# A change to a kernel

A Trainium2 kernel in raw Bass. Each change is traced through the code before it is run; then its result is given, and at the end why.

## The inputs

From the reference program:

~~~python
kernel_name = 'mk_vit_tower_d2_tok_img4096_r4_d197e6'
~~~

The reference program's inputs, by name, type and shape:

~~~text
x: float32 [32, 64, 64, 2]
L0_tok_A_abslog: float32 [64, 64]
L0_tok_A_phase: float32 [64, 64]
L0_attn_Wq: float32 [1024, 1024]
L0_attn_Wk: float32 [1024, 1024]
L0_attn_Wv: float32 [1024, 1024]
L0_attn_Wo: float32 [1024, 1024]
L0_ffn_w_idx: int32 [1024, 1024]
L0_ffn_absmax: float32 [16384]
L0_ffn_bias: float32 [1024]
L1_attn_W_in: float32 [4096, 1024]
L1_attn_conv_w: float32 [2048, 4]
L1_attn_conv_b: float32 [2048]
L1_attn_Wx: float32 [96, 2048]
L1_attn_dt_ln_w: float32 [64]
L1_attn_b_ln_w: float32 [16]
L1_attn_c_ln_w: float32 [16]
L1_attn_Wdt: float32 [2048, 64]
L1_attn_dt_bias: float32 [2048]
L1_attn_A: float32 [2048, 16]
L1_attn_D_param: float32 [2048]
L1_attn_W_out: float32 [1024, 2048]
L1_ffn_W_base: float32 [1024, 1024]
L1_ffn_b_base: float32 [1024]
L1_ffn_W_router: float32 [8, 1024]
L1_ffn_A: float32 [8, 16, 1024]
L1_ffn_B: float32 [8, 1024, 16]
~~~

## The kernel

This version passes the check below. Parts that the changes do not touch are left out, as marked.

~~~python
from contextlib import ExitStack
import numpy as np
import concourse.bass as bass
from concourse import mybir
F32 = mybir.dt.float32
F32R = mybir.dt.float32r
BF16 = mybir.dt.bfloat16
I32 = mybir.dt.int32
ALU = mybir.AluOpType
ACT = mybir.ActivationFunctionType
AXX = mybir.AxisListType.X
P = 128
NSEQ, S, E = 32, 64, 1024
NMODE = 64
KC = E // P
NB = 8
NBLK = NSEQ // NB
T = NB * S
DI = 2048
DC = DI // P
NST, RDT, TAPS = 16, 64, 4
PRM = RDT + 2 * NST
# ... lines 23 to 29 left out
QKV0, WO0, FFN0, WIN0, GATE0, WOUT0, LA0, LB0, BASE0, NSTRIP = 0, 24, 32, 40, 56, 72, 88, 89, 90, 98
RAW = 2
SPL = 4
AHEAD = 3
# ... lines 34 to 120 left out
class Own:
    def __init__(self, eng, sem, start=0):
        self.eng, self.sem, self.start, self.n = eng, sem, start, 0
    def link(self, ins):
        self.n += 1
        ins.then_inc(self.sem, 1)
        self.eng.wait_ge(self.sem, self.start + self.n)
def tower(nc, ins, out, nblk=NBLK, stop=9):
    with ExitStack() as ctx:
        def sem(name):
            return ctx.enter_context(nc.semaphore(name))
        def sb(name, shape, dt=F32, c=ctx):
            return c.enter_context(nc.sbuf_tensor("sb_" + name, shape, dt))
# ... lines 134 to 141 left out
        bias = sb("bias", [P, KC, 2])
        lnw = sb("lnw", [P, 1])
        def C(name, a=0, n=None):
            c0, w = CCOL[name]
            return cst[:, c0 + a:c0 + (w if n is None else a + n)]
        with ExitStack() as c:
# ... lines 148 to 162 left out
            with ExitStack() as c2:
                etab = sb("etab", [P, S, 32], F32, c2)
                etabs = sb("etabs", [P, S, 12], F32, c2)
                wrk = sb("wrk", [P, 2, S, 32], F32, c2)
                xin = sb("xin", [P, 2, S, NSEQ], F32, c2)
            with ExitStack() as c2:
                low = sb("low", [P, 2, FG, 4, 32], F32, c2)
                low_im = sb("low_im", [P, FG, 4, 32], F32, c2)
                high_ = sb("high", [P, 2, 2, FG, NBLK, KC, NB], F32, c2)
        xs = sb("xs", [P, T])
        hs = xs
        with ExitStack() as c:
            cb_lo = sb("cb_lo", [P, 2, NB, 4, S], F32, c)
        h = sb("h", [P, KC, T])
        raw = sb("raw", [P, RAW, KC, P])
        wh = sb("wh", [P, SPL, KC, P], F32R)
        wl = sb("wl", [P, SPL, KC, P], F32R)
        u = sb("u", [P, DC, T])
        with ExitStack() as c:
            ah = sb("ah", [P, KC, T], F32R, c)
            al = sb("al", [P, KC, T], F32R, c)
            xc = sb("xc", [P, KC, T], F32, c)
            xh = sb("xh", [P, KC, T], F32R, c)
            xl = sb("xl", [P, KC, T], F32R, c)
            rstd = sb("rstd", [P, T], F32, c)
            rcos = sb("rcos", [P, NB, S], F32, c)
            rsin = sb("rsin", [P, NB, S], F32, c)
            with ExitStack() as c2:
                qc = sb("qc", [P, T], F32, c2)
                qs = sb("qs", [P, T], F32, c2)
                kc = sb("kc", [P, T], F32, c2)
                ks = sb("ks", [P, T], F32, c2)
                vf = sb("vf", [P, T], F32, c2)
                vT = sb("vT", [P, T], F32, c2)
                sm = sb("sm", [P, NB, S], F32, c2)
                pT = sb("pT", [P, T], F32, c2)
# ... lines 199 to 208 stand in the diff
            wT = sb("wT", [P, T], F32, c)
# ... lines 210 to 215 stand in the diff
            xsh = sb("xsh", [P, T], F32R, c)
            xsl = sb("xsl", [P, T], F32R, c)
            pick = sb("pick", [P, NST, P], F32R, c)
        with ExitStack() as c:
            cb_hi = sb("cb_hi", [P, 2, NB, 4, S], F32, c)
            dgB = sb("dgB", [P, XT, NQ, 2, 4, 32], F32, c)
            wst = sb("wst", [P, RING, NB, 4, S], F32, c)
            twin = sb("twin", [P, 2, T], F32, c)
            gin = sb("gin", [P, 2, T], F32, c)
            dA = sb("dA", [P, RING, NB, 4, S], F32, c)
# ... lines 226 to 231 left out
        with ExitStack() as c:
# ... lines 233 to 235 left out
        psg = ctx.enter_context(nc.psum_tensor("psg", [P, 4, 512], F32))
        psx = ctx.enter_context(nc.psum_tensor("psx", [P, 4, 512], F32))
# ... lines 238 to 246 left out
        s_h0 = sem("s_h0")
# ... lines 248 to 253 left out
        s_diag, s_keep = sem("s_diag"), sem("s_keep")
        s_dqa = [sem(f"s_dqa{n}") for n in range(2)]
        s_raw = [sem(f"s_raw{n}") for n in range(RAW)]
        s_wh, s_wl, s_strip = sem("s_wh"), sem("s_wl"), sem("s_strip")
# ... lines 258 to 260 left out
        s_mean, s_xc, s_sq, s_squ = sem("s_mean"), sem("s_xc"), sem("s_sq"), sem("s_squ")
# ... lines 262 to 272 left out
        s_prm, s_prms, s_prmA, s_xs = sem("s_prm"), sem("s_prms"), sem("s_prmA"), sem("s_xs")
# ... lines 274 to 280 left out
        s_own = {n: sem(f"s_own_{n}") for n in ("norm", "soft", "conv", "scale", "prm", "sp", "y", "route")}
# ... lines 282 to 287 left out
        s_rout, s_w16, s_wTm, s_wT, s_hw, s_hwh, s_hwl = (sem(n) for n in (
# ... lines 289 to 293 left out
        CR_STRIP, CR_WL, CR_UPD, CR_CONV, CR_U, CR_GT = 1, 2, 4, 4, 2, 4
# ... lines 295 to 303 left out
        def slot(b, i):
            return (b * NSTRIP + i) % SPL
# ... lines 306 to 320 left out
        def _(sp):
# ... lines 322 to 333 left out
            for dst, src in ((wxT[:, :, :], ins["wx"]),
                             (a_sb[:, :], ins["a"]), (wr[:, :, :], ins["wr"]), (conv[:, :, :], ins["conv"]),
                             (bias[:, :, :], ins["bias"]), (lnw[0:PRM, :], ins["lnw"])):
# ... lines 337 to 349 left out
            def strips(b, i0, n4, src, s0):
                with loop(sp, n4) as jj:
                    for q in range(4):
                        i = i0 + q
                        sp.wait_ge(s_wl, b * NSTRIP + jj * 4 + (i - RAW) + 1 + CR_WL)
                        sp.dma_start(raw[:, i % RAW, :, :].rearrange("p k c -> p (k c)"), src[jj * 4 + (s0 + q)]
                                     ).then_inc(s_raw[i % RAW], 16)
            def first_strips(b, i0=0, i1=4):
                for i in range(i0, i1):
                    sp.wait_ge(s_wl, b * NSTRIP + i - RAW + 1 + CR_WL)
                    sp.dma_start(raw[:, i % RAW, :, :].rearrange("p k c -> p (k c)"), ins["w"][i]
                                 ).then_inc(s_raw[i % RAW], 16)
            for b in range(nblk):
                if stop >= 2:
                    if b == 0:
# ... lines 365 to 373 stand in the diff
                    strips(b, FFN0, 2, w_ffn, 0)
                if stop >= 4:
                    strips(b, WIN0, 4, ins["w"], WIN0 - KC)
                    sp.wait_ge(s_upd, b * UPDS + 16 + CR_UPD)
# ... lines 378 to 382 left out
                    for i in range(WOUT0, WOUT0 + 4):
                        sp.wait_ge(s_wl, b * NSTRIP + i - RAW + 1 + CR_WL)
# ... lines 385 to 396 left out
                            sp.wait_ge(s_dm, b * DC + m + 1 + CR_DM)
                            sp.dma_start(wdt[:, q, :], ins["wdt"][m + 2]).then_inc(s_wdt[q], 16)
                    sp.wait_ge(s_p, b * DC * G + DC * G)
                    settle(sp)
# ... lines 401 to 406 stand in the diff
                    for i in range(LA0, NSTRIP):
                        sp.wait_ge(s_wl, b * NSTRIP + i - RAW + 1 + CR_WL)
                        sp.dma_start(raw[:, i % RAW, :, :].rearrange("p k c -> p (k c)"), ins["w"][i - KC]
                                     ).then_inc(s_raw[i % RAW], 16)
                if b + 1 < nblk:
                    first_strips(b + 1)
# ... lines 413 to 420 left out
        def _(pool):
            pool.sem_inc(s_out, 16)
            def split(b, i0, jj=0):
                i = b * NSTRIP + jj * 4 + i0
                pool.wait_ge(s_wh, i + 1)
                pool.tensor_tensor(rest(b, i0), raw[:, i0 % RAW, :, :],
                                   high(b, i0).bitcast(F32), ALU.subtract).then_inc(s_wl, 1)
            def splits(b, i0, i1):
                for i in range(i0, i1):
                    split(b, i)
            def split_loop(b, i0, n4):
                with loop(pool, n4) as jj:
                    for q in range(4):
                        split(b, i0 + q, jj)
            pool.sem_inc(s_wl, CR_WL)
# ... lines 436 to 461 left out
        def _(act):
            A = act.activation
            act.sem_inc(s_strip, CR_STRIP)
# ... lines 465 to 474 left out
            def masks(i):
# ... lines 476 to 481 left out
                for j in range(BY_ACT[i]):
# ... lines 483 to 485 left out
                    A(away[:, at % 2, :, :], dqf[:, q, :, :], ACT.Abs, bias=C("minus", BY_DVE[i] + j, 1)).then_inc(s_away, 1)
# ... lines 487 to 489 left out
                    A(mka[:, at % RING_ACT, :, :], away[:, at % 2, :, :], ACT.Relu, bias=C("one"), scale=-1.0).then_inc(s_mka, 1)
            def copies(g):
                for n in range(4 * g, 4 * g + 4):
                    act.wait_ge(s_filt, n + 1)
                    A(hT[:, :, :, :, 2 * n:2 * n + 2].rearrange("p b k c e -> p (b k c) e"),
                      psg[:, n % 4, :].rearrange("p (e x) -> p x e", e=2), ACT.Copy).then_inc(s_hT, 1)
# ... lines 496 to 498 left out
            A(tab[:, 0, :, :], tab[:, 0, :, :], ACT.Sin, bias=0.0).then_inc(s_tabA, 1)
            masks(2)
            act.wait_ge(s_tab, TAB_SIN[1])
            A(tab[:, 1, :, :], tab[:, 1, :, :], ACT.Sin, bias=0.0).then_inc(s_tabA, 1)
            masks(3)
            act.wait_ge(s_tab, TAB_SIN[2])
            A(tabs[:, :, :, :], tabs[:, :, :, :], ACT.Sin, bias=0.0).then_inc(s_tabA, 1)
# ... lines 506 to 509 left out
            A(etab[:, :, :], etab[:, :, :], ACT.Exp).then_inc(s_tabA, 1)
            A(etabs[:, :, :], etabs[:, :, :], ACT.Exp).then_inc(s_tabA, 1)
            A(gco[:, 2, :], mode[:, 0, :], ACT.Exp).then_inc(s_tabA, 1)
# ... lines 513 to 518 left out
            def split(b, i0, jj=0):
                act.wait_ge(s_raw[i0 % RAW], 16 * (b * (NSTRIP // RAW) + strip_use(i0, jj, RAW) + 1))
                if b or i0 >= SPL:
                    act.wait_ge(s_strip, strip_done(b, jj * 4 + (i0 - SPL)))
                A(high(b, i0), raw[:, i0 % RAW, :, :], ACT.Copy).then_inc(s_wh, 1)
            def norm(b, L):
                for k in range(KC):
                    act.wait_ge(s_xc, b * LNU + L * KC + k + 1)
# ... lines 527 to 535 stand in the diff
                own = Own(act, s_act, b * U_ACT + min(L, 3) + L // 3)
                own.link(A(tA[:, :], psx[:, 1, :], ACT.Ln, bias=C("eps_ln")))
                A(tB[:, :], tA[:, :], ACT.Exp, scale=-0.5).then_inc(s_r0, 1)
            def mean_copy(b):
                act.wait_ge(s_fm, b + 1)
                A(tA[:, :], psx[:, 0, :], ACT.Copy).then_inc(s_fmc, 1)
            U_ACT = 4 + 1
            act.wait_ge(s_cst, 16 * 6)
            for b in range(nblk):
                act.preload_act_table_set(LN_EXP)
# ... lines 546 to 554 stand in the diff
                            A(sm[:, :, :], sm[:, :, :], ACT.Exp, scale=0.125).then_inc(s_exp, 1)
                        if j < KC:
                            split(b, 3 * j + 3)
                        if j >= 1:
# ... lines 559 to 561 left out
                            A(pT[:, :], psg[:, 3, :], ACT.Copy).then_inc(s_ptc, 1)
                        if j < KC:
                            split(b, 3 * j + 4)
                        if j >= 1:
                            act.wait_ge(s_ao, b * KC + j)
                            if b == 0 and j == 1:
                                act.wait_ge(s_keep, 32)
                            A(ah[:, j - 1, :], ao[:, :, :].rearrange("p b s -> p (b s)"), ACT.Copy).then_inc(s_ah, 1)
                        if j < KC:
                            split(b, 3 * j + 5)
# ... lines 572 to 574 left out
                            A(vf[:, :], psg[:, 2, :], ACT.Copy).then_inc(s_v, 1)
                    with loop(act, 2) as jj:
                        for q in range(4):
                            if stop >= 3:
                                split(b, WO0 + AHEAD + q, jj)
                            elif q < 1:
                                pass
                    if stop == 2:
                        for i in range(WO0 + AHEAD, FFN0):
                            split(b, i)
                if stop >= 3:
                    norm(b, 1)
                    if stop >= 4:
                        with loop(act, 2) as jj:
                            for q in range(4):
                                split(b, FFN0 + AHEAD + q, jj)
                    else:
                        for i in range(FFN0 + AHEAD, WIN0):
# ... lines 593 to 598 stand in the diff
                            split(b, WIN0 + AHEAD + q, jj)
                            act.wait_ge(s_conv, b * DC + m + 1 + CR_CONV)
                            A(u[:, bass.ds(m, 1), :].rearrange("p o t -> p (o t)"),
                              cv[:, q % 2, :, :].rearrange("p b s -> p (b s)"), ACT.Silu,
                              bias=conv[:, bass.ds(m, 1), TAPS:TAPS + 1].rearrange("p o t -> p (o t)")).then_inc(s_u, 1)
                    def soft(m):
                        x = psg[:, 2, :]
# ... lines 606 to 609 left out
                        A(spt[:, 0, :], x, ACT.Abs, bias=dt_bias).then_inc(s_sp, 1)
                        A(dlt[:, m % 2, :], x, ACT.Relu, bias=dt_bias).then_inc(s_sp, 1)
                        act.wait_ge(s_sp, at + 2)
                        A(x, spt[:, 0, :], ACT.Exp, scale=-1.0).then_inc(s_sp, 1)
                        act.wait_ge(s_sp, at + 3)
                        A(spt[:, 1, :], x, ACT.Identity, bias=C("one")).then_inc(s_sp1, 1)
                        act.wait_ge(s_sp1, b * DC + m + 1)
                        A(spt[:, 0, :], spt[:, 1, :], ACT.Ln).then_inc(s_sp2, 1)
                    def settled(m):
                        act.wait_ge(s_dlt, b * DC + m + 1 + CR_DLT)
                        A(dlt[:, m % 2, :], psg[:, 2, :], ACT.Copy).then_inc(s_dlc, 1)
                    def transposed(m):
# ... lines 622 to 624 left out
                        A(duT[:, m % 2, :], psg[:, 3, :], ACT.Copy).then_inc(s_duT, 1)
                    def diagonal(m):
                        act.wait_ge(s_y, b * DC + m - 1 + CR_Y)
                        A(dgD[:, m % 2, :], C("ident"), ACT.Copy, scale=conv[:, m, TAPS + 2:TAPS + 3]).then_inc(s_dgD, 1)
                    def parts(m):
# ... lines 630 to 632 left out
                        for r in range(2):
                            ins_ = A(twin[:, r, :], psg[:, r, :], ACT.Copy)
                        ins_.then_inc(s_part, 1)
                    def decay(m, k):
# ... lines 637 to 639 left out
                        for n in range(4):
                            ins_ = A(dA[:, (m * NQ + k) % RING, :, n, 1:S], dlt[:, m % 2, :].rearrange("p (b s) -> p b s", b=NB)[:, :, 1:S],
                                     ACT.Exp, scale=a_sb[:, m * NST + 4 * k + n:m * NST + 4 * k + n + 1])
                        ins_.then_inc(s_dA, 1)
                    def prm_square():
                        act.wait_ge(s_prm, 2 * b + 1)
                        A(sq[0:PRM, 0, :], psx[0:PRM, 0, :], ACT.Square).then_inc(s_prms, 1)
# ... lines 647 to 654 stand in the diff
                    def spread_even(k):
                        act.wait_ge(s_hst, 16 * b + 16)
                        for n in (4 * k, 4 * k + 2):
                            act.wait_ge(s_bcm, b * NST + n + 1)
                            A((cb_lo, cb_hi)[n // 8][:, n // 4 % 2, :, n % 4, :],
                              psx[:, n % 4, :].rearrange("p (b s) -> p b s", b=NB), ACT.Copy).then_inc(s_bc[0], 1)
                    for m in range(DC):
                        split(b, GATE0 + AHEAD + m)
                        act.wait_ge(s_gr, b * DC + m + 1)
                        act.wait_ge(s_gst[m % 2], b * 16 * (DC // 2) + m // 2 * 16 + 16)
                        A(gt[:, m % 2, :], psg[:, m % 2, :], ACT.Silu).then_inc(s_gt, 1)
# ... lines 666 to 668 left out
                        if m == 0:
                            A(pick[0:PRM, :, :], C("ident", RDT + NST, NST)[0:PRM, :].unsqueeze(2).to_broadcast([PRM, NST, P]),
# ... lines 671 to 703 left out
                            transposed(m + 1)
                            decay(m + 1, 1)
                            diagonal(m + 1)
                    parts(DC - 1)
# ... lines 708 to 728 stand in the diff
            mm = pe.matmul
            pe.wait_ge(s_mode, 80)
            pe.wait_ge(s_diag, 16)
            def dequant(i):
# ... lines 733 to 735 left out
                def codes(n, mask, first, last):
                    for part in range(PART0[n], PART0[n + 1]):
                        for r in range(2):
                            ins_ = mm(psx[64 * r:64 * r + 64, q, :], dg[:, part, :].bitcast(BF16), mask[:, r, :],
# ... lines 740 to 749 left out
            def filters(g):
                pe.wait_ge(s_px, g + 1)
                for n in range(FG // 2):
# ... lines 753 to 755 left out
                    for e in range(2):
                        for part in range(2):
                            ins_ = mm(psg[:, at % 4, 256 * e:256 * e + 256], low[:, g % 2, 2 * n + e, :, :].rearrange("p a b -> p (a b)"),
# ... lines 759 to 762 left out
                dequant(i)
            for g in range(S // FG):
                filters(g)
                for i in LATE[g]:
# ... lines 767 to 773 stand in the diff
                for w_, x_ in ((wh, X), (wl, X), (wh, Xl)):
                    for k in range(KC):
# ... lines 776 to 781 stand in the diff
            def normed(b, L):
                return (lambda k: pe.wait_ge(s_xh, b * LNU + L * KC + k + 1),
                        lambda k: pe.wait_ge(s_xl, b * LNU + L * KC + k + 1))
            def over_tiles(bank, weights, x, k):
                for c in range(4):
                    ins_ = mm(psx[32 * c:32 * c + 32, bank, :], weights(k + c), x(k + c), start=(k == 0), stop=(k == 4))
                return ins_
# ... lines 789 to 795 stand in the diff
            def pair_of(b, i0, banks, X, Xl, ready):
                def highs(k):
                    ready[0](k)
                    for s in range(2):
                        for n, w_ in enumerate((wh, wl)):
                            mm(psg[:, banks[s], :], w_[:, slot(b, i0 + s), k, :], X[:, k, :], start=(k == 0 and n == 0), stop=False)
                def lows(s, ks):
                    for k in ks:
                        ready[1](k)
                        ins_ = mm(psg[:, banks[s], :], wh[:, slot(b, i0 + s), k, :], Xl[:, k, :], start=False, stop=(k == KC - 1))
                        if k == KC - 1:
                            ins_.then_inc(s_strip, 1)
                for s in range(2):
                    pe.wait_ge(s_wl, b * NSTRIP + i0 + s + 1 + CR_WL)
                return highs, lows
            def strip_pair(b, i0, banks, X, Xl, ready, L):
                highs, lows = pair_of(b, i0, banks, X, Xl, ready)
# ... lines 813 to 819 left out
            def strip_over_two(b, i0, jj, bank, X, Xl, ready):
                for s in range(2):
                    pe.wait_ge(s_wl, b * NSTRIP + jj * 4 + i0 + s + 1 + CR_WL)
                    for k in range(KC):
                        ready[0](k + KC * s)
                        for n, w_ in enumerate((wh, wl)):
                            mm(psg[:, bank, :], w_[:, slot(b, i0 + s), k, :], X[:, k + KC * s, :],
                               start=(k == 0 and n == 0 and s == 0), stop=False)
                for s in range(2):
# ... lines 829 to 832 left out
                    ins_.then_inc(s_strip, 1)
# ... lines 834 to 839 left out
                    ins_ = over_tiles(0, lambda n: C("over32"), lambda n: block_in(b, n), k)
                ins_.then_inc(s_fm, 1)
            def mean_fold(b):
                pe.wait_ge(s_fmc, b + 1)
                mm(psx[:, 0, :], C("mean"), tA[:, :], start=True, stop=True).then_inc(s_mean, 1)
            def norm(b, L):
                pe.wait_ge(s_hs, (3 * b + L) * (KC + 1))
                mm(psx[:, 0, :], C("mean"), hs[:, :], start=True, stop=True).then_inc(s_mean, 1)
            def upd(b, n):
                pe.wait_ge(s_upd, b * UPDS + n + CR_UPD)
# ... lines 850 to 857 left out
            for b in range(nblk):
                if stop >= 2:
# ... lines 860 to 862 left out
                    def turned(j):
                        pe.wait_ge(s_prob, b * KC + j)
                        for t in range(4):
                            ins_ = pe.transpose(psg[:, 3, t * P:(t + 1) * P],
                                                sm[:, 2 * t:2 * t + 2, :].rearrange("p b s -> p (b s)"), C("ident"))
                        ins_.then_inc(s_ptm, 1)
                    def weighted(j):
                        pe.wait_ge(s_ptc, b * KC + j)
                        settle(pe)
                        for par in range(2):
                            for bb in range(par, NB, 2):
                                for e in range(2):
                                    r0 = 64 * par
                                    ins_ = mm(psx[64 * e:64 * e + 64, 2 + par, bb * S:(bb + 1) * S],
                                              vf[r0:r0 + 64, (bb // 2) * P + 64 * e:(bb // 2) * P + 64 * e + 64],
                                              pT[r0:r0 + 64, (bb // 2) * P + 64 * e:(bb // 2) * P + 64 * e + 64],
                                              start=True, stop=True)
                        ins_.then_inc(s_pv, 1)
                    def logits(j):
# ... lines 882 to 885 left out
                        for e in range(2):
                            for bb in range(NB):
                                r0 = 64 * e
                                ins_ = mm(psx[r0:r0 + 64, 2 + e, bb * S:(bb + 1) * S],
                                          qc[r0:r0 + 64, bb * S:(bb + 1) * S], kc[r0:r0 + 64, bb * S:(bb + 1) * S],
                                          start=True, stop=True)
                        ins_.then_inc(s_logit, 1)
                    def values(j):
                        pe.wait_ge(s_vT, b * KC + j + 1)
                        for t in range(T // P):
                            ins_ = pe.transpose(psg[:, 2, t * P:(t + 1) * P], vT[:, t * P:(t + 1) * P], C("ident"))
                        ins_.then_inc(s_vtm, 1)
                    if b >= 1:
                        upd(b - 1, 24 + 7)
                    strip_pair(b, 0, (0, 1), xh, xl, normed(b, 0), 0)
                    strip(b, 2, 0, 2, xh, xl)
                    pe.wait_ge(s_qk, b * 16 + 1)
                    strip(b, 3, 0, 0, xh, xl)
                    logits(0)
                    values(0)
                    for j in range(1, KC):
# ... lines 907 to 918 stand in the diff
                                                                   lambda k: pe.wait_ge(s_al, b * KC + k + 1)))
                    for k in range(KC - 1):
                        highs(k)
                    turned(KC)
                    for s in range(2):
                        lows(s, range(3))
                    weighted(KC)
# ... lines 926 to 931 left out
                if stop >= 3:
                    norm(b, 1)
                    out_loop(b, FFN0, 1, xh, xl, normed(b, 1), 1)
                if stop >= 4:
                    norm(b, 2)
                    for m in range(DC):
                        if m == 0:
                            pe.wait_ge(s_conv, b * DC + 1 - 3 + CR_CONV)
                            strip_pair(b, WIN0, (0, 1), xh, xl, normed(b, 2), 2)
                        if m >= 2:
                            pe.wait_ge(s_conv, b * DC + m - 3 + CR_CONV)
                            strip(b, WIN0 + m, 0, m % 4, xh, xl)
                    def tokens(a, i):
                        return a.rearrange("p (j t e) -> p j t e", j=2, e=2)[:, i // 2, :, i % 2]
                    def delta(m):
# ... lines 947 to 951 left out
                        mm(psg[:, 2, :], wdt[:, m % 2, :], xs[0:RDT, :], start=True, stop=True).then_inc(s_dm, 1)
# ... lines 953 to 961 left out
                    def drives(m, g):
# ... lines 963 to 966 left out
                        for e in range(2):
                            i = 2 * j + e
                            for r in range(2):
                                r0 = 64 * r
# ... lines 971 to 974 left out
                    def sums(m, k, half):
# ... lines 976 to 980 left out
                        for c in range(2):
                            for r in range(2):
                                r0 = 64 * r
# ... lines 984 to 1006 left out
                    def prm_means():
                        pe.wait_ge(s_prms, b + 1)
                        mm(psx[0:PRM, 1, :], C("rms", 0, PRM)[0:PRM, :], sq[0:PRM, 0, :], start=True, stop=True).then_inc(s_prm, 1)
# ... lines 1010 to 1015 left out
                    def c_rows(k):
                        if k == 0:
                            pe.wait_ge(s_pick, b + 1)
                        for n in range(4 * k, 4 * k + 4):
# ... lines 1020 to 1022 left out
                            mm(psx[:, n % 4, :], pick[0:PRM, n, :], xsl[0:PRM, :], start=False, stop=True).then_inc(s_bcm, 1)
# ... lines 1024 to 1061 left out
                    with loop(pe, 4) as jj:
                        for q in range(2):
                            upd(b, 16 + jj * 2 + q - 1)
                            if q == 0:
                                strip_over_two(b, WOUT0, jj, 0, yh, yl,
                                           (lambda k: pe.wait_ge(s_yh, b * DC + k + 1),
                                            lambda k: pe.wait_ge(s_yl, b * DC + k + 1)))
                            else:
                                strip(b, WOUT0 + 2, jj, q, yh, yl, True, False)
# ... lines 1071 to 1081 stand in the diff
                        ins_ = over_tiles(2, lambda n: wr[:, n, :], lambda n: xc[:, n, :], k)
                    ins_.then_inc(s_rout, 1)
                    for k in range(KC):
                        pe.wait_ge(s_xl, b * LNU + 3 * KC + k + 1)
                        if k == 4:
                            variance(b, 3)
                        ins_ = mm(psg[:, 3, :], wh[:, slot(b, LA0), k, :], xl[:, k, :], start=False, stop=(k == KC - 1))
                    ins_.then_inc(s_strip, 1)
                    def base(m):
                        upd(b, 24 + max(m - 3, 0))
                        strip(b, BASE0 + m, 0, m % 4, xh, xl, True, False)
                    def lora(m):
# ... lines 1094 to 1121 stand in the diff
        def _(v):
            tt, ts, stt = v.tensor_tensor, v.tensor_scalar, v.scalar_tensor_tensor
            v.sem_inc(s_dm, CR_DM)
            v.sem_inc(s_u, CR_U)
# ... lines 1126 to 1134 left out
            own = Own(v, s_tab)
            reg, reg2 = wrk[:, 0, :, :], wrk[:, 1, :, :]
            ph = mode[:, 1, :]
            def masks(i):
# ... lines 1139 to 1142 left out
                for j in range(BY_DVE[i]):
# ... lines 1144 to 1146 left out
                    ts(mkd[:, at % RING_DVE, :, :], dqf[:, q, :, :], C("code", j, 1), None, ALU.is_equal).then_inc(s_mkd, 1)
            def weights(i):
# ... lines 1149 to 1153 left out
                tt(dqw[:, q, :], psx[:, q, :], dqa[:, q, :], ALU.mult).then_inc(s_dq, 1)
            def reduce_turns(dst, ang, tmp, cols):
# ... lines 1156 to 1222 left out
            for e in range(2):
# ... lines 1224 to 1227 left out
                own.link(stt(g2, gim, C("gmix", 4 * e + 3, 1), g2, ALU.mult, ALU.add))
# ... lines 1229 to 1232 left out
            for e in range(2):
# ... lines 1234 to 1236 left out
                own.link(tt(coef[:, e, :, :], coef[:, e, :, :], x, ALU.add))
            masks(7)
            def powers(g):
# ... lines 1240 to 1245 left out
                for e in range(2):
                    for blk in range(NBLK):
                        tt(high_[:, g % 2, e, :, blk, :, :],
                           coef[:, e, a:z, blk * NB:(blk + 1) * NB].unsqueeze(2).to_broadcast([P, FG, KC, NB]),
                           tabs[:, e, a:z, 4:12].unsqueeze(3).to_broadcast([P, FG, KC, NB]), ALU.mult)
# ... lines 1251 to 1254 left out
                tt(low[:, g % 2, :, :, :], low[:, g % 2, :, :, :], low_im[:, :, :, :], ALU.add).then_inc(s_px, 1)
            powers(0)
            masks(8)
            for g in range(S // FG):
                if g + 1 < S // FG:
                    powers(g + 1)
                for i in LATE[g]:
# ... lines 1262 to 1272 stand in the diff
            def norm(b, L):
                def low(k):
                    v.wait_ge(s_xh, b * LNU + L * KC + k + 1)
                    tt(xl[:, k, :], xc[:, k, :], xh[:, k, :].bitcast(F32), ALU.subtract).then_inc(s_xl, 1)
# ... lines 1277 to 1279 left out
                else:
# ... lines 1281 to 1283 left out
                    for k in range(KC):
                        centre(b, L, k)
                        if k >= 2:
                            low(k - 2)
# ... lines 1288 to 1294 stand in the diff
                    own.link(tt(rcos[:, :, :], over_b("cos"), r, ALU.mult))
                    own.link(tt(rsin[:, :, :], over_b("sin"), r, ALU.mult))
            def scaled(b, at, x):
                Own(v, s_own["scale"], b * SCALES + at).link(tt(x, x, rstd[:, :], ALU.mult))
# ... lines 1299 to 1303 left out
            def add_to_sum(b, L, m):
                v.wait_ge(s_upd, b * UPDS + (L - 1) * 8 + m + 1 + CR_UPD)
                v.wait_ge(s_hs, (3 * b + L - 1) * (KC + 1) + m + 1)
                tt(hs[:, :], hs[:, :], hk(m), ALU.add).then_inc(s_hs, 1)
            def add_loop(b, i0, which, L=None):
                if L is not None:
                    start_sum(b, L)
                for m in range(KC):
                    if True:
# ... lines 1313 to 1315 left out
                        else:
                            v.wait_ge(s_strip, strip_done(b, m + i0))
                        if which is None:
                            if m == 0 and b >= 1:
                                v.wait_ge(s_out, 16 * b + 16)
                            tt(h[:, m, :], block_in(b, m), psg[:, q, :], ALU.add).then_inc(s_upd, 1)
                        else:
                            scaled(b, m + 2 + which * KC, psg[:, q, :])
                            stt(hk(m), psg[:, q, :], bias[:, m, which:which + 1],
                                hk(m), ALU.add, ALU.add).then_inc(s_upd, 1)
# ... lines 1326 to 1333 left out
            for b in range(nblk):
                if stop >= 2:
                    norm(b, 0)
                    for j in range(KC + 1):
# ... lines 1338 to 1355 left out
                        if j < KC:
                            for t, (xcos, xsin) in enumerate(((qc, qs), (kc, ks))):
                                v.wait_ge(s_strip, strip_done(b, 3 * j + t))
# ... lines 1359 to 1364 left out
                            for t, xsin in enumerate((qs, ks)):
# ... lines 1366 to 1368 left out
                                v.stream_shuffle(psx[:, t, :], xsin[:, :], [n ^ 1 for n in range(32)]).then_inc(s_perm, 1)
# ... lines 1370 to 1377 left out
                        if j < KC:
                            for t, xcos in enumerate((qc, kc)):
                                v.wait_ge(s_qk, b * 16 + 2 * j + 1 + t)
                                v.wait_ge(s_perm, b * 16 + 2 * j + 1 + t)
                                tt(xcos[:, :], xcos[:, :], psx[:, t, :], ALU.add).then_inc(s_rot, 1)
                        if j >= 1:
                            v.wait_ge(s_ah, b * KC + j)
                            v.wait_ge(s_ao, b * KC + j)
                            if b == 0 and j == 1:
                                v.wait_ge(s_keep, 32)
                            tt(al[:, j - 1, :], ao[:, :, :].rearrange("p b s -> p (b s)"), ah[:, j - 1, :].bitcast(F32),
                               ALU.subtract).then_inc(s_al, 1)
                        if j < KC:
                            v.wait_ge(s_strip, strip_done(b, 3 * j + 2))
                            if j >= 1:
                                v.wait_ge(s_vtm, b * KC + j)
                            tt(vT[:, :], psg[:, 2, :], rstd[:, :], ALU.mult).then_inc(s_vT, 1)
# ... lines 1395 to 1399 left out
                if stop >= 4:
                    v.wait_ge(s_upd, b * UPDS + 16 + CR_UPD)
                    norm(b, 2)
                    with loop(v, DC // 4) as jj:
                        for q in range(4):
# ... lines 1405 to 1410 left out
                            v.wait_ge(s_strip, strip_done(b, m + WIN0))
# ... lines 1412 to 1414 left out
                            for d in (1, 2, 3):
                                ins_ = stt(y[:, :, d:S], x[:, :, 0:S - d], tap(3 - d), y[:, :, d:S], ALU.mult, ALU.add)
# ... lines 1417 to 1419 left out
                    def soft_sum(m):
                        x = psg[:, 2, :]
                        own = Own(v, s_own["sp"], b * 3 * DC + m * 3)
                        v.wait_ge(s_sp1, b * DC + m + 1)
                        own.link(stt(x, spt[:, 1, :], 1.0, x, ALU.subtract, ALU.subtract))
                        own.link(tt(x, dlt[:, m % 2, :], x, ALU.subtract))
                    def drive_sum(m):
                        x = psg[:, 2, :]
                        own = Own(v, s_own["sp"], b * 3 * DC + m * 3 + 2)
# ... lines 1429 to 1431 left out
                        own.link(tt(x, spt[:, 0, :], x, ALU.add))
                        tt(du[:, :], x, u[:, m, :], ALU.mult).then_inc(s_dlt, 1)
                    def gated(m):
                        v.wait_ge(s_fin, b * DC + m + 1)
                        v.wait_ge(s_gin[m % 2], 16 * (b * (DC // 2) + m // 2 + 1))
                        tt(u[:, m, :], psg[:, 2, :], gin[:, m % 2, :], ALU.mult).then_inc(s_y, 1)
                    def scan(m, g):
# ... lines 1439 to 1445 left out
                        v.tensor_tensor_scan(wst[:, x, 4 * j:4 * j + 4, :, :].rearrange("p b n s -> p (b n s)"),
                                             dA[:, x, 4 * j:4 * j + 4, :, :].rearrange("p b n s -> p (b n s)"),
                                             psx[:, 2 * j:2 * j + 2, :].rearrange("p a t -> p (a t)"), 0.0,
                                             ALU.mult, ALU.add).then_inc(s_scan, 1)
# ... lines 1450 to 1457 stand in the diff
                    def diagonals():
                        v.wait_ge(s_bt, b + 1)
                        for i in range(XT):
                            for e in range(2):
                                ins_ = tt(dgB[:, i, :, e, :, :],
                                          psg[:, 3, i * PRM + RDT:i * PRM + RDT + NST].rearrange("p (k n) -> p k n", n=4)
                                          .unsqueeze(3).to_broadcast([P, NQ, 4, 32]),
                                          C("token", 32 * e, 32).unsqueeze(1).unsqueeze(1).to_broadcast([P, NQ, 4, 32]), ALU.mult)
                        ins_.then_inc(s_dgB, 1)
                    def spread_odd(k):
                        v.wait_ge(s_hst, 16 * b + 16)
                        for n in (4 * k + 1, 4 * k + 3):
                            v.wait_ge(s_bcm, b * NST + n + 1)
                            v.tensor_copy((cb_lo, cb_hi)[n // 8][:, n // 4 % 2, :, n % 4, :],
                                          psx[:, n % 4, :].rearrange("p (b s) -> p b s", b=NB)).then_inc(s_bc[1], 1)
                    for m in range(DC):
                        v.wait_ge(s_strip, strip_done(b, m + GATE0))
                        tt(psg[:, m % 2, :], psg[:, m % 2, :], rstd[:, :], ALU.mult).then_inc(s_gr, 1)
# ... lines 1476 to 1501 left out
                    with loop(v, 4) as jj:
                        for q in range(2):
                            m = jj * 2 + q
                            v.wait_ge(s_strip, strip_done(b, m * 2 + 1 + WOUT0))
                            tt(hk(m), hk(m), psg[:, q, :], ALU.add).then_inc(s_upd, 1)
                            add_to_sum(b, 3, m)
                if stop >= 5:
# ... lines 1509 to 1519 left out
                    tt(tB[:, :], psx[:, 2, :], rstd[:, :], ALU.mult).then_inc(s_lg, 1)
# ... lines 1521 to 1543 left out
                    v.wait_ge(s_strip, strip_done(b, LA0))
                    tt(wT[:, :], wT[:, :], psg[:, 3, :], ALU.mult).then_inc(s_hw, 1)
                    v.wait_ge(s_hw, b + 1)
# ... lines 1547 to 1595 left out
~~~

## The check

Each version is built for the chip and then run in the instruction-level simulator with its race detector on. The run must end, and the outputs must be finite and agree with the reference within bounds. A version can fail by a data race, a semaphore race, a deadlock, NaN or inf, wrong values, a read of memory that it has not written, or a refusal by the build. The simulator fills memory that was never written with NaN and refuses most reads of bytes that still belong to an earlier tile. The race detector takes semaphore waits and drains, with what follows from them, as order. Queue order serves between TensorE's matmuls and transposes, except in the row-tile case below; on another engine it does not order a compute instruction's write after an earlier compute instruction's read, whatever the distance. It also counts as data races, when nothing orders them, two engines on one PSUM bank and 32-partition quadrant, reads included; two matmuls from different row tiles of one tiling mode into one bank and quadrant; and two Pool instructions in which different Q7 cores both read or both write the same 16 partitions, the cores being counted from each operand's start partition. A wait on an engine's compute instruction covers its earlier compute instructions. Most reads of SBUF or PSUM bytes last written under another tensor's name are refused, padding included.

## Change 1, to the kernel above

~~~diff
--- before.py
+++ after.py
@@ -199,10 +199,9 @@
                 ao = sb("ao", [P, NB, S], F32, c2)
                 smx = sb("smx", [P, 2, NB], F32, c2)
             with ExitStack() as c2:
-                sq = sb("sq", [P, 4, T], F32, c2)
+                sq = sb("sq", [P, KC, T], F32, c2)
                 tA = sb("tA", [P, T], F32, c2)
-                tB = sb("tB", [P, T], F32, c2)
-                cv = sb("cv", [P, 2, NB, S], F32, c2)
+                tB = tA
                 rt = sb("rt", [P, 8, 32], F32, c2)
         with ExitStack() as c:
             lb = [sb(f"lb{n}", [P, KC, P], F32R, c) for n in range(2)]
@@ -210,6 +209,9 @@
             w16 = sb("w16", [P, T // P, P], F32, c)
             hwh = sb("hwh", [P, T], F32R, c)
             hwl = sb("hwl", [P, T], F32R, c)
+        with ExitStack() as c:
+            sb("over_lb", [P, 4, T], F32, c)
+            cv = sb("cv", [P, 2, NB, S], F32, c)
         with ExitStack() as c:
             sb("over_a", [P, 2 * KC, T], F32, c)
             gt = sb("gt", [P, 2, T], F32, c)
@@ -365,9 +367,8 @@
                         first_strips(0, 0, 2)
                         for n in (2, 3, 1):
                             sp.dma_start(h0[n], hT[:, n, :, :, :].rearrange("p k b s -> p k (b s)")).then_inc(s_keep if n > 1 else s_h0, 16)
-                        first_strips(0, 2, 4)
-                        sp.wait_ge(s_h0, 16)
-                        sp.wait_ge(s_keep, 32)
+                            if n > 1:
+                                first_strips(0, n, n + 1)
                     strips(b, QKV0 + 4, 5, ins["w"], 4)
                     strips(b, WO0, 2, ins["w"], WO0)
                 if stop >= 3:
@@ -401,6 +402,9 @@
                     sp.dma_start(h[:, :, :], h0[b]).then_inc(s_hld, 16)
                     strips(b, WOUT0 + 4, 3, ins["w"], WOUT0 + 4 - KC)
                     if b + 1 < nblk:
+                        if b == 0:
+                            sp.wait_ge(s_h0, 16)
+                            sp.wait_ge(s_keep, 32)
                         sp.wait_ge(s_yl, (b + 1) * DC)
                         sp.dma_start(u[:, 0:KC, :], h0[b + 1]).then_inc(s_h, 16)
                 if stop >= 5:
@@ -527,9 +531,7 @@
                     if L == 0 and b >= 1:
                         act.wait_ge(s_xfree, b)
                     A(xh[:, k, :], xc[:, k, :], ACT.Copy).then_inc(s_xh, 1)
-                    if k == 4:
-                        act.wait_ge(s_squ, 8 * b + 2 * L + 1)
-                    A(sq[:, k % 4, :], xc[:, k, :], ACT.Square).then_inc(s_sq, 1)
+                    A(sq[:, k, :], xc[:, k, :], ACT.Square).then_inc(s_sq, 1)
                 act.wait_ge(s_squ, 8 * b + 2 * L + 2)
                 A(tA[:, :], psx[:, 1, :], ACT.Copy).then_inc(s_sqc, 1)
                 act.wait_ge(s_var, 4 * b + L + 1)
@@ -546,9 +548,11 @@
                 if stop >= 2:
                     if b == 0:
                         mean_copy(0)
-                    for i in range(AHEAD):
+                    for i in range(AHEAD if b else 2):
                         split(b, i)
                     norm(b, 0)
+                    if b == 0:
+                        split(b, 2)
                     for j in range(KC + 1):
                         if j >= 1:
                             act.wait_ge(s_ein, b * KC + j)
@@ -593,6 +597,8 @@
                             split(b, i)
                 if stop >= 4:
                     norm(b, 2)
+                    if b == 0:
+                        act.wait_ge(s_h0, 16)
                     with loop(act, DC // 4) as jj:
                         for q in range(4):
                             m = jj * 4 + q
@@ -647,8 +653,8 @@
                     def prm_root():
                         act.wait_ge(s_prm, 2 * b + 2)
                         own = Own(act, s_act, b * U_ACT + 3)
-                        own.link(A(tA[0:PRM, :], psx[0:PRM, 1, :], ACT.Ln, bias=C("eps_rms")[0:PRM, :]))
-                        A(tB[0:PRM, :], tA[0:PRM, :], ACT.Exp, scale=-0.5).then_inc(s_prmA, 1)
+                        own.link(A(sq[0:PRM, 1, :], psx[0:PRM, 1, :], ACT.Ln, bias=C("eps_rms")[0:PRM, :]))
+                        A(sq[0:PRM, 1, :], sq[0:PRM, 1, :], ACT.Exp, scale=-0.5).then_inc(s_prmA, 1)
                     def prm_high():
                         act.wait_ge(s_xs, b + 1)
                         A(xsh[0:PRM, :], xs[0:PRM, :], ACT.Copy).then_inc(s_xsh, 1)
@@ -708,21 +714,22 @@
                     act.wait_ge(s_y, (b + 1) * DC + CR_Y)
                     for m in range(DC):
                         A(yh[:, m, :], u[:, m, :], ACT.Copy).then_inc(s_yh, 1)
-                    for i in range(WOUT0 + AHEAD, BASE0 + 1 if stop >= 5 else LA0):
+                    for i in range(WOUT0 + AHEAD, BASE0 + 2 if stop >= 5 else LA0):
                         split(b, i)
                 if stop >= 5:
                     norm(b, 3)
-                    split(b, BASE0 + 1)
                     split(b, BASE0 + 2)
+                    split(b, BASE0 + 3)
                     act.wait_ge(s_rex, 2 * b + 1)
                     A(rt[:, 5, 0:4], rt[:, 5, 0:4], ACT.Exp).then_inc(s_rex, 1)
+                    split(b, BASE0 + 4)
                     act.wait_ge(s_wTm, b + 1)
                     A(wT[:, :], psx[:, 1, :], ACT.Copy).then_inc(s_wT, 1)
                     act.wait_ge(s_hw, b + 1)
                     A(hwh[:, :], wT[:, :], ACT.Copy).then_inc(s_hwh, 1)
                     if b + 1 < nblk:
                         mean_copy(b + 1)
-                    for i in range(BASE0 + 3, NSTRIP):
+                    for i in range(BASE0 + 5, NSTRIP):
                         split(b, i)
         @block.tensor
         def _(pe):
@@ -767,7 +774,7 @@
                     dequant(i)
             pe.wait_ge(s_cst, 16 * 6)
             pe.wait_ge(s_dq, HALVES)
-            def strip(b, i0, jj, bank, X, Xl, start=True, stop_=True, k0=0):
+            def strip(b, i0, jj, bank, X, Xl, start=True, stop_=True, k0=0, between=None):
                 pe.wait_ge(s_wl, b * NSTRIP + jj * 4 + i0 + 1 + CR_WL)
                 s_ = slot(b, i0)
                 n = 0
@@ -776,6 +783,8 @@
                         ins_ = mm(psg[:, bank, :], w_[:, s_, k, :], x_[:, k0 + k, :],
                                   start=start and n == 0, stop=stop_ and n == 3 * KC - 1)
                         n += 1
+                        if n == KC + 4 and between:
+                            between()
                         if n == 2 * KC and isinstance(jj, int) and i0 + 4 * jj == NSTRIP - 1:
                             ins_.then_inc(s_xfree, 1)
                 return ins_.then_inc(s_strip, 1)
@@ -789,7 +798,7 @@
             def stat(b, L, k):
                 if k % 4 == 3:
                     pe.wait_ge(s_sq, b * LNU + L * KC + k + 1)
-                    over_tiles(1, lambda n: C("over32"), lambda n: sq[:, n % 4, :], k - 3).then_inc(s_squ, 1)
+                    over_tiles(1, lambda n: C("over32"), lambda n: sq[:, n, :], k - 3).then_inc(s_squ, 1)
             def variance(b, L):
                 pe.wait_ge(s_sqc, 4 * b + L + 1)
                 mm(psx[:, 1, :], C("mean"), tA[:, :], start=True, stop=True).then_inc(s_var, 1)
@@ -907,12 +916,16 @@
                         if j >= 2:
                             pe.wait_ge(s_qk, b * 16 + 2 * j - 1)
                             strip(b, 3 * j, 0, 0, xh, xl)
-                        turned(j)
+                        if j >= 2:
+                            turned(j)
                         pe.wait_ge(s_qk, b * 16 + 2 * j)
                         strip(b, 3 * j + 1, 0, 1, xh, xl)
-                        weighted(j)
+                        if j >= 2:
+                            weighted(j)
+                        else:
+                            turned(j)
                         pe.wait_ge(s_v, b * KC + j)
-                        strip(b, 3 * j + 2, 0, 2, xh, xl)
+                        strip(b, 3 * j + 2, 0, 2, xh, xl, between=None if j >= 2 else lambda: weighted(1))
                         logits(j)
                         values(j)
                     highs, lows = pair_of(b, WO0, (0, 1), ah, al, (lambda k: pe.wait_ge(s_ah, b * KC + k + 1),
@@ -1071,11 +1084,14 @@
                                 strip(b, WOUT0 + 3, jj, q, yh, yl, False, True, KC)
                 if stop >= 5:
                     norm(b, 3)
-                    pe.wait_ge(s_wl, b * NSTRIP + LA0 + 1 + CR_WL)
+                    upd(b, 24)
+                    for i in (LA0, BASE0):
+                        pe.wait_ge(s_wl, b * NSTRIP + i + 1 + CR_WL)
                     for k in range(KC):
                         pe.wait_ge(s_xh, b * LNU + 3 * KC + k + 1)
-                        for n, w_ in enumerate((wh, wl)):
-                            mm(psg[:, 3, :], w_[:, slot(b, LA0), k, :], xh[:, k, :], start=(k == 0 and n == 0), stop=False)
+                        for i, q in ((LA0, 3), (BASE0, 0)):
+                            for n, w_ in enumerate((wh, wl)):
+                                mm(psg[:, q, :], w_[:, slot(b, i), k, :], xh[:, k, :], start=(k == 0 and n == 0), stop=False)
                         stat(b, 3, k)
                     settle(pe)
                     for k in (0, 4):
@@ -1094,28 +1110,32 @@
                         for n, (w_, x_) in enumerate(((high, hwh), (rest, hwh), (high, hwl))):
                             ins_ = mm(psg[:, m % 4, :], w_(b, LB0)[:, m, :], x_[:, :], start=False, stop=(n == 2))
                         ins_.then_inc(s_base, 1)
-                    base(0)
+                    for k in range(KC):
+                        ins_ = mm(psg[:, 0, :], wh[:, slot(b, BASE0), k, :], xl[:, k, :], start=False, stop=False)
+                    ins_.then_inc(s_strip, 1)
+                    base(1)
                     pe.wait_ge(s_lg, b + 1)
                     for t in range(T // P):
                         ins_ = mm(psx[:, 3, t * NEXP:(t + 1) * NEXP], tB[:, t * P:(t + 1) * P], C("pick8"), start=True, stop=True)
                         if t == 0:
                             ins_.then_inc(s_strip, 1)
                     ins_.then_inc(s_rT, 1)
-                    base(1)
+                    base(2)
                     pe.wait_ge(s_w16, b + 1)
                     for t in range(T // P):
                         ins_ = pe.transpose(psx[:, 1, t * P:(t + 1) * P], w16[:, t, :], C("ident"))
                     ins_.then_inc(s_wTm, 1)
                     if b + 1 < nblk:
                         first_mean(b + 1)
-                    base(2)
+                    pe.wait_ge(s_hw, b + 1)
+                    base(3)
                     pe.wait_ge(s_hwl, b + 1)
                     pe.wait_ge(s_wl, b * NSTRIP + LB0 + 1 + CR_WL)
-                    for m in range(3):
+                    for m in range(4):
                         lora(m)
                     if b + 1 < nblk:
                         mean_fold(b + 1)
-                    for m in range(3, KC):
+                    for m in range(4, KC):
                         base(m)
                         lora(m)
         @block.vector
@@ -1262,11 +1282,11 @@
                     masks(i)
             for i in range(HALVES - 2, HALVES):
                 weights(i)
-            def newton(own, var, eps, r0, tmp, r):
-                own.link(stt(tmp, var, eps, r0, ALU.add, ALU.mult))
-                own.link(tt(tmp, tmp, r0, ALU.mult))
-                own.link(ts(tmp, tmp, -0.5, 1.5, ALU.mult, ALU.add))
-                own.link(tt(r, r0, tmp, ALU.mult))
+            def newton(own, var, eps, r0, r):
+                own.link(stt(var, var, eps, r0, ALU.add, ALU.mult))
+                own.link(tt(var, var, r0, ALU.mult))
+                own.link(ts(var, var, -0.5, 1.5, ALU.mult, ALU.add))
+                own.link(tt(r, var, r0, ALU.mult))
             def centre(b, L, k):
                 x = h[:, k, :] if L else block_in(b, k)
                 tt(xc[:, k, :], x, psx[:, 0, :], ALU.subtract).then_inc(s_xc, 1)
@@ -1288,7 +1308,7 @@
                     low(KC - 2)
                     low(KC - 1)
                 v.wait_ge(s_r0, 4 * b + L + 1)
-                newton(Own(v, s_own["norm"], b * 16 + L * 4), psx[:, 1, :], C("eps_ln"), tB[:, :], tA[:, :], rstd[:, :])
+                newton(Own(v, s_own["norm"], b * 16 + L * 4), psx[:, 1, :], C("eps_ln"), tB[:, :], rstd[:, :])
                 if L == 0:
                     r = rstd[:, :].rearrange("p (b s) -> p b s", b=NB)
                     own = Own(v, s_own["scale"], b * SCALES)
@@ -1450,8 +1470,8 @@
                     def prm_norm():
                         v.wait_ge(s_prmA, b + 1)
                         own = Own(v, s_own["prm"], b * 4)
-                        newton(own, psx[0:PRM, 1, :], C("eps_rms")[0:PRM, :], tB[0:PRM, :], tA[0:PRM, :], tB[0:PRM, :])
-                        stt(xs[0:PRM, :], psx[0:PRM, 0, :], lnw[0:PRM, :], tB[0:PRM, :], ALU.mult, ALU.mult).then_inc(s_xs, 1)
+                        newton(own, psx[0:PRM, 1, :], C("eps_rms")[0:PRM, :], sq[0:PRM, 1, :], sq[0:PRM, 1, :])
+                        stt(xs[0:PRM, :], psx[0:PRM, 0, :], lnw[0:PRM, :], sq[0:PRM, 1, :], ALU.mult, ALU.mult).then_inc(s_xs, 1)
                     def prm_low():
                         v.wait_ge(s_xsh, b + 1)
                         tt(xsl[0:PRM, :], xs[0:PRM, :], xsh[0:PRM, :].bitcast(F32), ALU.subtract).then_inc(s_xsl, 1)
~~~

### Trace

1. The hunks, in order.
 - `sq` becomes `[P, KC, T]`; `tB = tA`; `cv` leaves that group.
 - A new stack places `cv` after 8 KiB of `over_lb`.
 - SP: strips 2 and 3 interleave with the `h0[2]` and `h0[3]` stores, and the waits on `s_h0` and `s_keep` move to just before the load from `h0[b + 1]`.
 - ACT `norm`: the `k == 4` wait on `s_squ` goes, and the index becomes `sq[:, k, :]`.
 - ACT: in block 0, `split(b, 2)` follows norm 0; a wait on `s_h0` precedes the WIN loop; `prm_root` uses `sq[0:PRM, 1, :]`; the tail splits shift by one or two.
 - PE: `strip` gains `between`; `stat` reads `sq[:, n, :]`; `turned(1)` and `weighted(1)` move; BASE0's high passes join LA0's; the base order shifts, with a new wait on `s_hw`.
 - DVE: `newton` works in place in `var`, psx bank 1.

2. Layout after `rsin`, T*4 = 2 KiB. Attention: qc 0, qs 2, kc 4, ks 6, vf 8, vT 10, sm 12, pT 14, ao 16, smx 18 KiB to 18 KiB + 64 B. Norm group: sq 0–16, tA 16–18, rt 18–19. The old norm group ended at 17 KiB, so this peak grows by under 1 KiB. The whole-SBUF total cannot be formed from the printed lines.

3. Do the new overlaps race? `sq[4..7]` lies on vf, vT, sm and pT. Norm 1 writes `sq` after `s_xc`; its mean waits on sums of the WO strips, which PE finishes after `weighted(KC)`, the last reader of pT and vf. `turned(KC)` and `values(7)` are earlier on PE. tA now lies on ao: ACT reads ao into `ah` and DVE into `al`, and both feed the WO strips before norm 1 writes tA. In the other direction, DVE writes ao only after the linked `newton`, the last reader of tA. These overlaps are ordered.

4. The removed wait on `s_squ`: `k = 4..7` no longer reuses slots 0–3. `stat` at k=3 reads `sq[0..3]` and at k=7 reads `sq[4..7]`, because `over_tiles` passes `k + c` with k equal to 0 and 4. The next norm's overwrite is covered by ACT's earlier `8 * b + 2 * L + 2` wait. Correct count.

5. `tB = tA`. The Ln into tA is linked, then Exp works in place and increments `s_r0`. `newton` forms (var+eps)·r0, then ·r0, then -0.5x+1.5, then ·r0: the same values. Each step has one PSUM tensor input and an fp32 output, within the Trainium skill's PSUM page, which allows a VectorE instruction at most one PSUM tensor input and requires 4-byte writes. `own.link` separates the steps. Bank 1's next PE write needs `s_sq`, hence `s_xc`, which DVE issues after `newton`; in norm 3 the transposes wait on `s_w16`.

6. Could `mean_copy(b + 1)` overwrite tB while the pick8 matmuls read it? ACT waits on `s_fm`, and PE issues `first_mean(b + 1)` after pick8; a wait on an engine's compute instruction covers its earlier compute instructions. `mean_fold` reads tA after `s_fmc`, with no printed tB writer between.

7. `prm_root`: Ln into `sq[0:PRM, 1, :]`, linked, Exp in place, then `s_prmA`. DVE's last step, `tt(r, var, r0)` with r = r0, is elementwise in place. Norm 3 rewrites `sq[:, 1, :]` after ACT's `s_xs` wait in `prm_high`. Whether an SSM tensor in lines 226 to 231 covers these bytes meanwhile is left out; the neighbouring `sq[0:PRM, 0, :]` is already live in that phase.

8. `cv` at 8–12 KiB of its stack shares bytes with `ah[:, 4:6, :]`, wT, w16 and cb_hi. DVE's first cv write follows `s_upd` 16 and a WIN strip, both past the PE reads of ah. ACT's cv reads reach DVE through `s_u`, then PE, long before wT or cb_hi is written. Reads of cv follow cv's own conv writes, so the name matches.

9. SP in block 0. Strip 2 waits for `s_wl` 3 (split 0 plus CR_WL = 2), strip 3 for 4. ACT splits 0 and 1 before norm 0, so both arrive. PE's `strip_pair(b, 0, ...)` needs only strips 0 and 1; strip 2 follows it, while ACT reaches `split(b, 2)` once norm's variance is served. Lines 813 to 819 and Pool's 436 to 461 are left out; no cycle appears in what is printed.

10. Who now guards the sources of the stores? `ah` and `al` writers each wait `s_keep` 32 at b=0, j=1. `u` is first written by ACT's Silu, now behind `act.wait_ge(s_h0, 16)`. SP waits on both before loading `h0[1]`. The address of hT is in lines left out, but the guards match an overlay on u, ah and al. cv is also behind DVE's `s_keep` wait.

11. `between`, j=1: `turned(1)` follows strip 4. In strip 5, after n = 12, `weighted(1)` waits `s_ptc`. ACT needs `s_ptm` and splits 4–6, where split 6 needs strip 2: all earlier. `s_v` 1 comes from ACT's iteration 0. The open group is psg bank 2; `weighted` writes psx banks 2 and 3, so no `has_written` bit of that group is cleared. DVE's wait for the product is met inside strip 5. No cycle.

12. Tail counts of `s_strip`, credit aside: LA0 89, base0 90, base1 91, pick8 92, base2 93, base3 94, base4 95. `split(91)` needs strip 87 (slot 3), done before norm 3. `split(92)` needs 89: slot 0, held by LA0. `split(93)` needs 90: slot 1, where LB0 uses lb. `split(94)` needs 91: slot 2, base0 finished. `split(95)` needs 92: slot 3, base1 finished. 96 and 97 need base2 and base3, their own holders. Next block's split 0 (slot 2) needs base4. All cover the holder.

13. Banks in the tail: `upd(b, 24)` frees psg bank 0 before BASE0's highs. base0 gets wh·xh, wl·xh, then wh·xl, all three terms, and `lora(0)` closes it. Bank 3 holds LA0's result until DVE's `tt(wT, ..., psg[:, 3, :])`; `pe.wait_ge(s_hw, b + 1)` precedes `base(3)`. base4 into bank 0 waits `upd(b, 25)`, after `lora(0)`.

14. Could that new `s_hw` wait deadlock? DVE needs wT from ACT, which needs `s_wTm`, issued before it, and `split(94)`, needing base1, also before it. base2 needs split 92, which needs only LA0. The chain advances.

15. The riskiest new access is `base(3)` over LA0's bank, closed by the `s_hw` wait. Remaining doubt lies in unseen layout and Pool order; no fault follows from the printed lines. The forecast is a pass.

Verdict before the run: it passes the check (chance of passing: 80 in 100).

### Result

The version passed the check. It also gave the right result on a Trainium2 chip.

## Why change 1 passed

A near version read memory that it had not written, or went out of bounds:

~~~text
RuntimeError: Attempt to read data for sbuf tensor sb_xh (id: 45) accessed memory that's potentially conflicting with
  - sb_tB (line 133, 
~~~

From that version to this one:

~~~diff
--- before.py
+++ after.py
@@ -202,4 +202,5 @@
                 sq = sb("sq", [P, KC, T], F32, c2)
                 tA = sb("tA", [P, T], F32, c2)
+                tB = tA
                 rt = sb("rt", [P, 8, 32], F32, c2)
         with ExitStack() as c:
@@ -210,6 +211,5 @@
             hwl = sb("hwl", [P, T], F32R, c)
         with ExitStack() as c:
-            sb("over_x_and_w", [P, 3 * KC + 4, T], F32, c)
-            tB = sb("tB", [P, T], F32, c)
+            sb("over_lb", [P, 4, T], F32, c)
             cv = sb("cv", [P, 2, NB, S], F32, c)
         with ExitStack() as c:
@@ -654,6 +654,6 @@
                         act.wait_ge(s_prm, 2 * b + 2)
                         own = Own(act, s_act, b * U_ACT + 3)
-                        own.link(A(tB[0:PRM, :], psx[0:PRM, 1, :], ACT.Ln, bias=C("eps_rms")[0:PRM, :]))
-                        A(tB[0:PRM, :], tB[0:PRM, :], ACT.Exp, scale=-0.5).then_inc(s_prmA, 1)
+                        own.link(A(sq[0:PRM, 1, :], psx[0:PRM, 1, :], ACT.Ln, bias=C("eps_rms")[0:PRM, :]))
+                        A(sq[0:PRM, 1, :], sq[0:PRM, 1, :], ACT.Exp, scale=-0.5).then_inc(s_prmA, 1)
                     def prm_high():
                         act.wait_ge(s_xs, b + 1)
@@ -1471,6 +1471,6 @@
                         v.wait_ge(s_prmA, b + 1)
                         own = Own(v, s_own["prm"], b * 4)
-                        newton(own, psx[0:PRM, 1, :], C("eps_rms")[0:PRM, :], tB[0:PRM, :], tB[0:PRM, :])
-                        stt(xs[0:PRM, :], psx[0:PRM, 0, :], lnw[0:PRM, :], tB[0:PRM, :], ALU.mult, ALU.mult).then_inc(s_xs, 1)
+                        newton(own, psx[0:PRM, 1, :], C("eps_rms")[0:PRM, :], sq[0:PRM, 1, :], sq[0:PRM, 1, :])
+                        stt(xs[0:PRM, :], psx[0:PRM, 0, :], lnw[0:PRM, :], sq[0:PRM, 1, :], ALU.mult, ALU.mult).then_inc(s_xs, 1)
                     def prm_low():
                         v.wait_ge(s_xsh, b + 1)
~~~

The easiest place to break was the home of `tB`. The norm writes it with `A(tB[:, :], tA[:, :], ACT.Exp, scale=-0.5)`, after ACT has written all eight slices of `xh` and before PE has finished the strips that read them. `tB` must therefore not lie on `xh`. `tB = tA` ensures that: `tA` stands in the stack that opens after `rsin`, past `xh` and `xl`.

The near version put `tB` behind `over_x_and_w`, in a stack that starts where `ah` starts. A slice of T floats is 2 KiB, so 3 * KC + 4 = 28 slices put `tB` at 56–58 KiB. `ah`, `al` and `xc` take 48 KiB and `xh` 48–64, so `tB` covered `xh[:, 4, :]`. A strip then read `sb_xh` where `sb_tB` had last been written, the pair the message names. The read was likely in the first norm's strips.

`cv` followed at 58–62 KiB, on `xh[:, 5:7, :]`; `over_lb` with 4 slices moves it to 8–12 KiB, on `ah[:, 4:6, :]`, which PE has finished reading by then.

The deciding rule comes from the check's text and the message: most reads of bytes last written under another tensor's name are refused, a strip's read of `xh` among them. On a chip the near version would likely feed wrong numbers to the strips (not run).

The trace in hindsight. The forecast was right. Steps 2, 5 and 8 decided it: the offsets after `rsin` keep `tA`, and so `tB`, clear of `xh`, and `cv` at 8–12 KiB lands on finished `ah` slices. One sentence of step 5 does not hold for norm 2: the next PE write to psx bank 1 there is `prm_means`, which waits on `s_prms` and not on `s_sq`; PE's earlier `s_conv` waits in the WIN loop put it after `newton`, so the conclusion stands. Recounted and holding: the norm group grows from 17 to 19 KiB, against 18 KiB + 64 B for attention; strips 2 and 3 wait for 3 and 4; the tail counts run 89 to 95. The trace named `base(3)` as the riskiest access and never set `tB` against `xh` in words. Step 7 left open what else covers `sq[:, 1, :]`, step 9 rested on left-out Pool lines, and step 10 guessed at `hT`'s address; the pass settles these for the checker, and the right result came on the chip too.

To carry over. When a scratch tensor is moved into an overlay stack by a padding tensor, add up its bytes against the tensors of the sibling stack, and check that none of those it covers is still to be read after the scratch is written, unless it is rewritten first.
